# A change to a kernel

A Trainium2 kernel in raw Bass. Each change is traced through the code before it is run; then its result is given, and at the end why.

## The inputs

From the reference program:

~~~python
kernel_name = 'mk_flamingo_gated_d4_seqx_r8_634b9e'
~~~

The reference program's inputs, by name, type and shape:

~~~text
x: float32 [8, 128, 512]
ctx_4096: float32 [8, 128, 512]
pos_BxS2: int32 [8, 128]
mask_BxSxS2_ik0: int32 [8, 128, 128]
g_xattn: float32 [4]
g_ffn: float32 [4]
L0_xattn_Wq: float32 [1536, 512]
L0_xattn_Wk: float32 [384, 512]
L0_xattn_Wv: float32 [384, 512]
L0_xattn_Wo: float32 [512, 1536]
L0_ffn_W_base: float32 [512, 512]
L0_ffn_gate_W: float32 [8, 512]
L0_ffn_A: float32 [8, 8, 512]
L0_ffn_B: float32 [8, 512, 8]
L1_ffn_W_base: float32 [512, 512]
L1_ffn_b_base: float32 [512]
L1_ffn_enc0: float32 [32, 512]
L1_ffn_enc1: float32 [8, 512]
L1_ffn_coefs0: float32 [3, 512, 32]
L1_ffn_coefs1: float32 [3, 512, 8]
L1_ffn_mask0: bool [3, 512, 32]
L1_ffn_mask1: bool [3, 512, 8]
L2_xattn_Wq: float32 [512, 4096]
L2_xattn_Wk: float32 [512, 1024]
L2_xattn_Wv: float32 [512, 1024]
L2_xattn_Wo: float32 [4096, 512]
L2_ffn_W_base: float32 [512, 512]
L2_ffn_b_base: float32 [512]
L2_ffn_W_router: float32 [8, 512]
L2_ffn_lora_A: float32 [8, 16, 512]
L2_ffn_lora_B: float32 [8, 512, 16]
L3_xattn_Wq: float32 [4096, 512]
L3_xattn_Wk: float32 [1024, 512]
L3_xattn_Wv: float32 [1024, 512]
L3_xattn_Wd: float32 [512, 4096]
L3_ffn_W_base: float32 [512, 512]
L3_ffn_b_base: float32 [512]
L3_ffn_W_gate: float32 [8, 512]
L3_ffn_W_thr: float32 [512]
L3_ffn_b_thr: float32 [1]
L3_ffn_A_w: float32 [8, 16, 512]
L3_ffn_B_w: float32 [8, 512, 16]
~~~

## The kernel

This version passes the check below. Parts that the changes do not touch are left out, as marked.

~~~python
from contextlib import ExitStack
import numpy as np
import concourse.bass as bass
from concourse import mybir
from concourse.alu_op_type import AluOpType as ALU
F32 = mybir.dt.float32
F32R = mybir.dt.float32r
I32 = mybir.dt.int32
U8 = mybir.dt.uint8
ACT = mybir.ActivationFunctionType
X_AXIS = mybir.AxisListType.X
B, P, D = 8, 128, 512
T = B * P
C = D // P
HALF = 4
GH = 4
NE = 8
RAW = 5
# ... lines 19 to 26 stand in the diff
FF_NEXT = {1: "A2", 2: "A3"}
PROLOGUE, NOW, BEFORE = range(3)
class Layer:
    def __init__(self, name, groups, hd, sources, rope, gate):
        self.name, self.groups, self.hd, self.sources, self.rope, self.gate = name, groups, hd, sources, rope, gate
        fill = FILL_TWO if sources == 2 else FILL_ROPE
        self.fill = {b: fill[b if 3 <= b <= 6 else (b - 4) % 8] for b in range(8)}
# ... lines 34 to 40 stand in the diff
        self.tiles = self.first[8] + self.per_group * (groups - 1) + sum(len(self.fill[k]) for k in range(3))
    def kinds(self, want, b, pro):
        n = lambda k: sum(1 for kind, _ in self.fill[k] if kind in want)
# ... lines 44 to 50 left out
        base = self.kinds(want, b, when != NOW) + inside
        return base if when == PROLOGUE else self.kinds_group(want) * g + base
    def tile(self, g, b, k, when=NOW):
        base = (self.off[b] if when == NOW else self.first[b]) + k
# ... lines 55 to 69 left out
def build(nc, inp, out):
    ctx = ExitStack()
    with ctx:
        sem = lambda name: ctx.enter_context(nc.semaphore(name))
# ... lines 74 to 78 left out
        def at(name, shape, dt, offset):
            return nc.alloc_sbuf_tensor_at(name, shape, dt, offset=offset)
# ... lines 81 to 89 left out
        r_wq, r_wkv, r_wo = region(16384), region(8192), region(16384)
# ... lines 91 to 93 left out
        ot_hi = new("ot_hi", [P, GH * P], F32R)
        ot_lo = new("ot_lo", [P, GH * P], F32R)
# ... lines 96 to 117 left out
        assert cursor[0] <= nc.sbuf_usable_end
        Lq = [Layer("L0", 4, 96, 2, False, 0), Layer("L2", 8, 128, 1, True, 4), Layer("L3", 8, 128, 1, True, 6)]
        for L in Lq:
# ... lines 121 to 132 stand in the diff
            L.k_lo = at(f"k_lo{n}", [P, B, s, P], F32R, r_k + kv)
            L.v_hi = at(f"v_hi{n}", [P, B, s, hd], F32R, r_v)
            L.v_lo = at(f"v_lo{n}", [P, B, s, hd], F32R, r_v + vb)
            L.pt_hi = at(f"pt_hi{n}", [P, s, GH * P], F32R, r_pt)
            L.pt_lo = at(f"pt_lo{n}", [P, s, GH * P], F32R, r_pt + s * 2048)
# ... lines 138 to 148 left out
        FF = []
# ... lines 150 to 189 left out
        ps = ctx.enter_context(nc.psum_tensor("ps", [P, 8, 512], F32))
        S_BANK, T_BANK, O_BANK, Y_BANK = 2, 4, 6, 7
        for L in Lq:
# ... lines 193 to 216 left out
        raw_in = [sem(f"raw_in{i}") for i in range(RAW)]
        w_head = sem("w_head")
        w_done = sem("w_done")
# ... lines 220 to 254 left out
        FM = {0: 0, 2: 8, 3: 16}
        FB = {1: 0, 2: 1, 3: 2}
        def slot(base, n_static, n):
# ... lines 258 to 263 stand in the diff
        def triple(pe, dst, l_hi, l_lo, r_hi, r_lo, start, stop):
            pe.matmul(dst, l_hi, r_hi, start=start, stop=False)
            pe.matmul(dst, l_hi, r_lo, start=False, stop=False)
            return pe.matmul(dst, l_lo, r_hi, start=False, stop=stop)
        block = ctx.enter_context(nc.Block())
        @block.sync
# ... lines 270 to 296 stand in the diff
                if f >= 1:
                    if f >= 2:
                        sp.wait_ge(b_x, B * (f - 1))
                    sp.dma_start(bias[:], inp[f"F{f}_bias"].broadcast_to([P, D])).then_inc(b_in, 16)
                for c in range(C):
                    load_tile(base, c, 0, 0, inp[f"F{f}_w"][c], D)
                if f != 1:
                    load_tile(base, C, 0, 0, inp[f"F{f}_ag"], C * FF[f]["cols"])
                    load_tile(base, C + 1, 0, 0, inp[f"F{f}_b"], D, FF[f]["er"])
            sp.dma_start(consts[:], inp["consts"]).then_inc(cst_in, 16)
            for b in range(B):
                sp.dma_start(x[:, b, :], inp["x"][b]).then_inc(x_in[b // 2], 16)
            sp.dma_start(gates[:], inp["gates"].broadcast_to([P, 8])).then_inc(g_in, 16)
            sp.dma_start(bthr[:], inp["b_thr"].broadcast_to([P, 1])).then_inc(g_in, 16)
            for c in range(C):
                sp.dma_start(ct_raw[:, c, :], inp["ctx_t"][c]).then_inc(ct_in, 16)
# ... lines 313 to 315 left out
            sp.wait_ge(Lq[0].s_y, last)
            sp.dma_start(tab_raw[:], inp["rope2"]).then_inc(tab_in, 16)
            sp.dma_start(pos_i[:], inp["pos"].broadcast_to([P, T])).then_inc(pos_in, 16)
            sp.dma_start(four[:], inp["fourier"]).then_inc(four_in, 16)
            sp.dma_start(cf_in[:], inp["F1_coef"]).then_inc(four_in, 16)
            sp.dma_start(cm_in[:], inp["F1_mask"]).then_inc(four_in, 16)
            sp.dma_start(enc[:], inp["F1_enc"]).then_inc(four_in, 16)
            sp.dma_start(sel_in[:], inp["sel"]).then_inc(sel_dma, 16)
            sp.dma_start(spread_in[:], inp["spread"]).then_inc(sel_dma, 16)
            feed_forward(1)
            sp.wait_ge(oh_mm, C)
            sp.dma_start(mask_in[:], inp["mask"]).then_inc(m_in, 16)
            sp.dma_start(causal[:], inp["causal"]).then_inc(m_in, 16)
            attention(Lq[1])
            feed_forward(2)
            sp.wait_ge(Lq[1].s_rope, Lq[1].ready("KQ", Lq[1].groups - 1, 1))
            sp.dma_start(rot3[:], inp["rope3"]).then_inc(rot3_in, 16)
            attention(Lq[2])
            feed_forward(3)
            for b in range(B):
                sp.wait_ge(f_x, FN[3] + b + 1)
                sp.dma_start(out[b], x[:, b, :]).then_inc(out_done, 16)
            sp.wait_ge(out_done, 16 * B)
        @block.tensor
        def _(pe):
            def norm_transpose(phase, b):
# ... lines 342 to 345 left out
                for c in range(C):
                    mm = pe.transpose(ps[:, b % 2, c * P:(c + 1) * P], xn[:, b % 2, c * P:(c + 1) * P], ident)
                mm.then_inc(ln_t, 1)
            def attention(L, phase):
                base, hd, after = W_BASE[phase], L.hd, "F" + phase[1]
                def fillers(b, i, when=NOW, only=None):
                    half = L.half[b]
                    tok = slice(half * HALF * P, (half + 1) * HALF * P)
                    ahead = 0 if when == PROLOGUE or b < 3 else 1
                    for k, (kind, n) in enumerate(L.fill[b]):
                        if only is not None and k != only:
                            continue
                        t, bank = L.tile(i, b, k, when)
                        last_user = L.two_before(b, k, when)
                        if last_user:
                            pb, pk, pw = last_user
                            if L.fill[pb][pk][0] == "V":
                                pe.wait_ge(L.s_v, L.index("V", i, pb, pk, pw) + 1)
                            elif L.fill[pb][pk][0] == "W":
                                pe.wait_ge(L.s_w, L.index("W", i, pb, pk, pw) + 1)
                            elif L.rope:
                                pe.wait_ge(L.s_rope, L.index("KQ", i, pb, pk, pw) + 1)
                            else:
                                pe.wait_ge(L.s_qk, L.index("KQ", i, pb, pk, pw) + 1)
                        if kind == "V":
                            pe.wait_ge(L.s_w, L.index("V", i, b, k, when) + 1)
                            for j in range(HALF):
                                mm = pe.transpose(ps[:, bank, j * hd:(j + 1) * hd], vt[0:hd, j * P:(j + 1) * P],
                                                  ident[0:hd, 0:hd])
                            mm.then_inc(L.s_proj, 1)
                            continue
                        w = WEIGHT_ORDER[(kind, n) if kind == "Q" else kind]
# ... lines 378 to 389 stand in the diff
                    bank = S_BANK + (b % 2 if L.sources == 1 else 0)
                    pe.wait_ge(L.s_e, B * i + b + 1)
                    if b % HALF == 0:
                        pe.wait_ge(L.s_qk, L.ready("KQ", i, b // HALF))
                    for h in range(GH):
                        at_ = ps[:, bank + h * L.keys // 512, (h * L.keys) % 512:(h * L.keys) % 512 + L.keys]
                        mm = triple(pe, at_, L.q_hi[0:hd, h, b * P:(b + 1) * P], L.q_lo[0:hd, h, b * P:(b + 1) * P],
                                    L.k_hi[0:hd, b].rearrange("p s k -> p (s k)"),
                                    L.k_lo[0:hd, b].rearrange("p s k -> p (s k)"), True, True)
                    mm.then_inc(L.s_s, 1)
                def transposes(b, i):
                    pe.wait_ge(L.s_p, B * i + b + 1)
                    for h in range(GH):
                        for s in range(L.sources):
                            at_ = (h * L.sources + s) * P
                            mm = pe.transpose(ps[:, T_BANK + s, h * P:(h + 1) * P], probs[:, at_:at_ + P], ident)
                    mm.then_inc(L.s_t, 1)
                def heads_out(b, i):
                    pe.wait_ge(L.s_pt, B * i + b + 1)
                    if b % HALF == 0:
                        pe.wait_ge(L.s_v, L.ready("V", i, b // HALF))
                    for s in range(L.sources):
                        mm = triple(pe, ps[0:hd, O_BANK, :], L.v_hi[:, b, s], L.v_lo[:, b, s],
                                    L.pt_hi[:, s], L.pt_lo[:, s], s == 0, s == L.sources - 1)
                    mm.then_inc(L.s_o, 1)
                def out_proj(b, i):
# ... lines 416 to 426 stand in the diff
                        if b == 1:
                            transposes(0, i)
                        scores(b, i)
                        if b >= 2:
                            transposes(b - 1, i)
                        if b >= 2:
                            out_proj(b - 2, i)
                        if b >= 1:
                            heads_out(b - 1, i)
                        if last and b >= 5:
                            norm_transpose(after, b - 5)
                        if b < 3 or (not last and b < B - 1):
                            fillers(b, i)
                    if not last:
                        fillers(B - 1, i, only=0)
                    transposes(B - 1, i)
                    out_proj(B - 2, i)
                    heads_out(B - 1, i)
                    if not last:
                        fillers(B - 1, i, only=1)
                    out_proj(B - 1, i)
                    if last:
                        norm_transpose(after, B - 5)
                n = 0
                for b in range(3, 8):
                    for k in range(len(L.fill[b])):
                        if phase == "A0":
                            l1_keys(n)
                        fillers(b, 0, PROLOGUE, only=k)
# ... lines 456 to 463 stand in the diff
                er, phase = F["er"], f"F{f}"
                def products(b):
                    rows = slice(b * P, (b + 1) * P)
                    pe.wait_ge(ln_done, LNT[phase] + b + 1)
                    if b == 0:
                        pe.wait_ge(w_done, base + (C + 2 if er else C))
                    if er:
                        if b >= 2:
                            pe.wait_ge(f_tdone, FM[f] + b - 1)
                        for c in range(C):
                            mm = triple(pe, ps[:, 2 + b % 2, 0:F["cols"]], xt_hi[:, c, rows], xt_lo[:, c, rows],
                                        F["ag_hi"][:, c], F["ag_lo"][:, c], c == 0, c == C - 1)
                        mm.then_inc(f_h, 1)
                    if b >= 4:
                        pe.wait_ge(f_x, FN[f] + b - 3)
                    for c in range(C):
                        mm = triple(pe, ps[:, 4 + b % 4, :], xt_hi[:, c, rows], xt_lo[:, c, rows],
                                    wt_hi[:, c], wt_lo[:, c], c == 0, c == C - 1 and not er)
                    if not er:
                        mm.then_inc(f_y, 1)
# ... lines 484 to 498 left out
            def l1_keys(s):
                if s <= B:
                    if s < B:
# ... lines 502 to 505 left out
                        for c in range(C):
                            mm = pe.transpose(ps[:, 2 + b % 2, c * P:(c + 1) * P],
                                              probs[:, b % 2 * D + c * P:b % 2 * D + (c + 1) * P], ident)
                        mm.then_inc(k_t, 1)
                    if s >= 1:
# ... lines 511 to 514 left out
                        for c in range(C):
                            mm = triple(pe, ps[:, 4 + b % 2, 0:P], kt_hi[:, b % 2, c], kt_lo[:, b % 2, c],
# ... lines 517 to 519 left out
            def l1_denominators():
                pe.wait_ge(sel_done, 1)
                for b in range(B):
                    pe.wait_ge(a_done, b + 1)
                    pe.matmul(ps[0:B * 8, 2, :], sel[:, b], e_hi[:, b], start=b == 0, stop=False)
                    mm = pe.matmul(ps[0:B * 8, 2, :], sel[:, b], e_lo[:, b], start=False, stop=b == B - 1)
# ... lines 526 to 540 left out
            def rope_tables():
                pe.wait_ge(tab_done, 1)
                for c in range(C):
                    pe.wait_ge(oh, c + 1)
                    for t in range(2):
                        for half in range(2):
                            bank, tok = 4 + 2 * t + half, slice(half * 512, (half + 1) * 512)
# ... lines 548 to 588 left out
        def _(v):
# ... lines 590 to 601 left out
            def norm_rows(phase, b):
# ... lines 603 to 608 left out
                v.tensor_scalar(xn[:, b % 2], x[:, b], mv[:, b % 2, 0:1], rstd[:, b % 2:b % 2 + 1],
                                ALU.subtract, ALU.mult).then_inc(ln_xn, 1)
            def norm_tail(phase, b):
                n = LNT[phase] + b
                v.wait_ge(ln_head, n + 1)
                cols = slice(b * P, (b + 1) * P)
                v.tensor_tensor(xt_lo[:, :, cols], ps[:, b % 2, :].rearrange("p (c t) -> p c t", c=C),
                                xt_hi[:, :, cols], ALU.subtract).then_inc(ln_done, 1)
# ... lines 617 to 623 left out
            def attention(L, phase):
                hd, after = L.hd, "F" + phase[1]
                def evacuate(b, k, i, when=NOW):
                    kind, n = L.fill[b][k]
                    half = L.half[b]
                    batches = slice(half * HALF, (half + 1) * HALF)
                    t, bank = L.tile(i, b, k, when)
                    if kind == "W":
                        return
                    if kind == "V":
                        v.wait_ge(L.s_v_head, L.index("V", i, b, k, when) + 1)
                        v.tensor_tensor(L.v_lo[:, batches, n],
                                        ps[:, bank, 0:HALF * hd].rearrange("p (b d) -> p b d", b=HALF),
                                        L.v_hi[:, batches, n], ALU.subtract).then_inc(L.s_v, 1)
                        return
                    m = L.index("KQ", i, b, k, when)
                    if not L.rope:
# ... lines 641 to 650 stand in the diff
                    if when != PROLOGUE or m >= 1:
                        v.wait_ge(L.s_rsum, m)
                    if when != PROLOGUE or m >= 2:
                        v.wait_ge(L.s_qk, m - 1)
# ... lines 655 to 657 left out
                    if L.name == "L2":
                        tok = slice(half * 512, (half + 1) * 512)
# ... lines 660 to 666 left out
                def row_max(b, i):
                    bank = S_BANK + (b % 2 if L.sources == 1 else 0)
# ... lines 669 to 685 left out
                def pt_tail(b, i):
                    v.wait_ge(L.s_pt_head, B * i + b + 1)
                    v.tensor_tensor(L.pt_lo[:], ps[:, T_BANK:T_BANK + L.sources, :], L.pt_hi[:],
# ... lines 689 to 695 stand in the diff
                                           in1=x[:, b], op0=ALU.mult, op1=ALU.add).then_inc(L.s_x, 1)
                def group(i, last):
                    for b in range(B):
                        if b == 1:
                            pt_tail(0, i)
                        if last and b == 3:
                            evacuate(b - 1, len(L.fill[b - 1]) - 1, i)
                        row_max(b, i)
                        if b >= 2:
                            pt_tail(b - 1, i)
                        if b >= 1 and (not last or b < 3):
                            evacuate(b - 1, len(L.fill[b - 1]) - 1, i)
                        if b >= 2:
                            residual(b - 2, i)
                        row_sum(b, i)
                        if b >= 1:
                            ot_tail(b - 1, i)
                        if b < 3 or (not last and b < B - 1):
                            for k in range(len(L.fill[b]) - 1):
                                evacuate(b, k, i)
                        if last and b >= 3:
                            v.wait_ge(L.s_x, B * i + b - 1)
                            norm_step(after, b - 3)
                    pt_tail(B - 1, i)
                    if not last and L.rope:
                        evacuate(B - 1, 0, i)
                    residual(B - 2, i)
                    ot_tail(B - 1, i)
                    if not last and not L.rope:
                        evacuate(B - 1, 0, i)
                    if not last:
                        evacuate(B - 1, 1, i)
                    residual(B - 1, i)
                v.sem_inc(L.s_x, 1)
                n = 0
                for b in range(3, 8):
                    for k in range(len(L.fill[b])):
                        n += 1
# ... lines 734 to 741 stand in the diff
                er, bank = FF[f]["er"], 2 + b % 2
                m = FM[f] + b
                logits = ps[:, bank, er:er + NE]
# ... lines 745 to 767 left out
            def threshold_gate(f, b):
                er, bank = FF[f]["er"], 2 + b % 2
                m = FM[f] + b
                v.wait_ge(f_h, m + 1)
                v.tensor_reduce(thr[:, 0:1], ps[:, bank, er:er + NE], X_AXIS, ALU.max, negate=True).then_inc(f_nmax, 1)
# ... lines 773 to 785 left out
            def weigh(f, b):
                er, bank, m = FF[f]["er"], 2 + b % 2, FM[f] + b
# ... lines 788 to 878 left out
            for c in range(C):
                v.wait_ge(ct_head, c + 1)
                v.tensor_tensor(ct_lo[:, c], ct_raw[:, c], ct_hi[:, c], ALU.subtract).then_inc(ct_done, 1)
# ... lines 882 to 898 left out
        def _(act):
            def norm_head(phase, b):
                n = LNT[phase] + b
                act.wait_ge(ln_t, n + 1)
                act.copy(xt_hi[:, :, b * P:(b + 1) * P],
                         ps[:, b % 2, :].rearrange("p (c t) -> p c t", c=C)).then_inc(ln_head, 1)
            def weight_head(base, n_static, per_loop, i, dst, cols, parts=P):
                s = raw_ready(act, base, n_static, per_loop, i)
                act.copy(dst, raw[0:parts, s, 0:cols]).then_inc(w_head, 1)
# ... lines 908 to 916 stand in the diff
                    t, bank = L.tile(i, b, k, when)
                    m, a = L.index("KQ", i, b, k, when), L.index("KQ", 0, b, k, when) % 2
                    if kind == "W":
                        act.wait_ge(L.s_proj, t + 1)
                        act.copy(vt[0:hd], ps[0:hd, bank, :]).then_inc(L.s_w, 1)
                        return
                    if kind == "V":
                        act.wait_ge(L.s_proj, t + 1)
                        act.copy(L.v_hi[:, half * HALF:(half + 1) * HALF, n],
                                 ps[:, bank, 0:HALF * hd].rearrange("p (b d) -> p b d", b=HALF)
                                 ).then_inc(L.s_v_head, 1)
# ... lines 928 to 933 stand in the diff
                    if L.rope:
                        act.wait_ge(L.s_rsum, m + 1)
                        src = rope_a[:, a]
                    else:
                        act.wait_ge(L.s_proj, t + 1)
                        src = ps[0:hd, bank, :]
                    act.copy(dst, src.rearrange("p (b t) -> p b t", b=HALF)).then_inc(L.s_qk_head, 1)
                def exps(b, i):
                    bank = S_BANK + (b % 2 if L.sources == 1 else 0)
                    act.wait_ge(L.s_nb, B * i + b + 1)
                    for h in range(GH):
                        at_ = h * L.keys
                        e = act.activation(probs[:, at_:at_ + L.keys],
                                           ps[:, bank + at_ // 512, at_ % 512:at_ % 512 + L.keys], ACT.Exp,
# ... lines 948 to 950 left out
                def pt_head(b, i):
                    act.wait_ge(L.s_t, B * i + b + 1)
# ... lines 953 to 959 stand in the diff
                            pt_head(b - 1, i)
                        late = b == 0 or not last or b <= 3
                        early = (b == 0 or not L.rope or L.fill[(b - 1) % 8][-1][0] == "W" or last and b == 3)
                        if late and early:
                            head((b - 1) % 8, len(L.fill[(b - 1) % 8]) - 1, i, NOW if b else BEFORE)
                        if L.rope and (b == 1 or b == 5 and not last):
                            head(b - 1, 0, i)
                        exps(b, i)
                        if late and not early:
                            head((b - 1) % 8, len(L.fill[(b - 1) % 8]) - 1, i, NOW if b else BEFORE)
                        if b >= 1:
                            o_head(b - 1, i)
                        if b < 3 or (not last and b < B - 1):
                            for k in range(len(L.fill[b]) - 1):
                                if not (L.rope and b % HALF == 0):
# ... lines 975 to 985 stand in the diff
                            weight_head(W_BASE[after], b - 4, 0, 0, wt_hi[:, b - 4], D)
                        if last and b >= 5:
                            norm_head(after, b - 5)
                    pt_head(B - 1, i)
                    o_head(B - 1, i)
# ... lines 991 to 997 stand in the diff
                n = 0
                for b in range(3, 8):
                    for k in range(len(L.fill[b])):
                        if (b, k) != (7, len(L.fill[7]) - 1):
                            n += 1
# ... lines 1003 to 1010 stand in the diff
                if F["er"]:
                    weight_head(base, C, 0, 0, F["ag_hi"][:].rearrange("p c n -> p (c n)"), C * F["cols"])
                    weight_head(base, C + 1, 0, 0, F["lb_hi"][0:F["er"]], D, F["er"])
            def feed_forward(f):
                F, phase = FF[f], f"F{f}"
                er = F["er"]
                for s in range(FF_START[f], B + 12 if f in FF_NEXT else B + 8):
# ... lines 1018 to 1028 left out
                    if er and 7 <= s < B + 7:
                        b = s - 7
                        act.wait_ge(f_t, FM[f] + b + 1)
                        act.copy(hwt_hi[0:er], ps[0:er, 2 + b % 2, 256:384]).then_inc(f_thead, 1)
# ... lines 1033 to 1050 left out
            def l1_attention():
# ... lines 1052 to 1067 left out
                act.copy(sin2[:], ps[:, 6:8, :].rearrange("p a b -> p (a b)")).then_inc(rot_out, 1)
                act.wait_ge(a_rec, 1)
                act.copy(ot_hi[0:B * 8], vt[0:B * 8]).then_inc(a_rhead, 1)
                for b in range(B):
# ... lines 1072 to 1074 left out
                    act.copy(probs[:, b % 2 * D:(b % 2 + 1) * D], ps[:, b % 2, :]).then_inc(a_copy, 1)
# ... lines 1076 to 1085 left out
            for c in range(C):
                act.copy(ct_hi[:, c], ct_raw[:, c]).then_inc(ct_head, 1)
# ... lines 1088 to 1100 left out
        def _(gp):
            def norm_rstd(phase, b):
                n = LN[phase] + b
                gp.wait_ge(ln_var, n + 1)
                if n >= 2:
                    gp.wait_ge(ln_xn, n - 1)
                gp.tensor_tensor(rstd[:, b % 2:b % 2 + 1], ve[:, b % 2:b % 2 + 1], minus_half[:],
# ... lines 1108 to 1125 stand in the diff
                    m, a = rotated(b, k, i, when)
                    gp.wait_ge(L.s_rope, m + 1)
                    gp.tensor_tensor(rope_a[:, a], rope_a[:, a], rope_b[:], ALU.add).then_inc(L.s_rsum, 1)
                def tail(b, k, i, when=NOW):
                    m, a = rotated(b, k, i, when)
                    kind, n = L.fill[b][k]
                    half = L.half[b]
                    if kind == "K":
                        lo, hi = (w[:, half * HALF:(half + 1) * HALF, n].rearrange("p b t -> p (b t)")
                                  for w in (L.k_lo, L.k_hi))
                    else:
                        lo, hi = (w[:, n, half * HALF * P:(half + 1) * HALF * P] for w in (L.q_lo, L.q_hi))
                    gp.wait_ge(L.s_qk_head, m + 1)
                    gp.tensor_tensor(lo, rope_a[:, a], hi, ALU.subtract).then_inc(L.s_qk, 1)
                def normalise(b, i):
                    gp.wait_ge(L.s_rs, B * i + b + 1)
# ... lines 1142 to 1144 left out
                def group(i, last):
                    for b in range(B):
                        late = L.rope and (b == 0 or not last or b <= 3)
                        pb = (b - 1) % 8
                        late = late and L.fill[pb][-1][0] != "W"
                        if late:
                            add_up(pb, len(L.fill[pb]) - 1, i, NOW if b else BEFORE)
                        if late and (b == 0 or last and b == 3):
# ... lines 1153 to 1159 stand in the diff
                            tail(pb, len(L.fill[pb]) - 1, i)
                        if L.rope and (not last or b < 3):
                            for k, (kind, _) in enumerate(L.fill[b][:-1]):
                                if kind in "KQ":
                                    add_up(b, k, i)
# ... lines 1165 to 1180 stand in the diff
                        for k, (kind, _) in enumerate(L.fill[b]):
# ... lines 1182 to 1189 stand in the diff
                if f == 1:
                    for c in range(C):
                        weight_tail(base, c, 0, 0, wt_lo[:, c], wt_hi[:, c], D)
                if F["er"]:
                    weight_tail(base, C, 0, 0, F["ag_lo"][:].rearrange("p c n -> p (c n)"),
                                F["ag_hi"][:].rearrange("p c n -> p (c n)"), C * F["cols"])
# ... lines 1196 to 1208 left out
            def add_bias(f, b):
                if b == 0:
                    gp.wait_ge(b_tg, FB[f] + 1)
                gp.wait_ge(ln_xn, LN[f"F{f}"] + b + 1)
                gp.tensor_tensor(x[:, b], x[:, b], bias[:], ALU.add).then_inc(b_x, 1)
            def own(ins):
                links[0] += 1
                ins.then_inc(pchain, 1)
                gp.wait_ge(pchain, links[0])
            links = [0]
            def l1_preparations():
                gp.wait_ge(pos_in, 16)
# ... lines 1221 to 1227 left out
                gp.wait_ge(four_in, 64)
# ... lines 1229 to 1232 left out
                for b in range(B):
                    ins = gp.tensor_tensor(kvs[:, b].rearrange("p (g e) -> p g e", e=16),
# ... lines 1235 to 1286 left out
def kernel(**inputs):
# ... lines 1288 to 1291 left out
    a = {k: _np.asarray(v) for k, v in inputs.items()}
    def proj_tiles(wq, wk, wv, hd, groups):
        q = wq.reshape(C, P, groups, GH, hd).transpose(2, 3, 1, 0, 4).reshape(groups, GH, P, C * hd)
# ... lines 1295 to 1300 stand in the diff
    arr["x"] = a["x"]
    arr["ctx"] = a["ctx_4096"]
    arr["ctx_t"] = a["ctx_4096"].reshape(T, C, P).transpose(1, 2, 0)
    arr["pos"] = a["pos_BxS2"].reshape(1, T)
# ... lines 1305 to 1312 stand in the diff
    arr["L3_out"] = a["L3_xattn_Wd"].T.reshape(8, GH, 128, D)
    for f in range(4):
        arr[f"F{f}_w"] = a[f"L{f}_ffn_W_base"].T.reshape(C, P, D)
        if f >= 1:
            arr[f"F{f}_bias"] = a[f"L{f}_ffn_b_base"].reshape(1, D)
    lora = {0: ("L0_ffn_A", "L0_ffn_gate_W", "L0_ffn_B"), 2: ("L2_ffn_lora_A", "L2_ffn_W_router", "L2_ffn_lora_B"),
            3: ("L3_ffn_A_w", "L3_ffn_W_gate", "L3_ffn_B_w")}
    for f, (la, lg, lb) in lora.items():
        cols = [a[la].reshape(-1, D).T, a[lg].T]
# ... lines 1322 to 1325 left out
    rows = lambda w: w.reshape(3, C, P, -1).transpose(2, 1, 0, 3)
# ... lines 1327 to 1339 left out
~~~

## The check

Each version is built for the chip and then run in the instruction-level simulator with its race detector on. The run must end, and the outputs must be finite and agree with the reference within bounds. A version can fail by a data race, a semaphore race, a deadlock, NaN or inf, wrong values, a read of memory that it has not written, or a refusal by the build. The simulator fills memory that was never written with NaN and refuses most reads of bytes that still belong to an earlier tile.

## Change 1, to the kernel above

~~~diff
--- before.py
+++ after.py
@@ -19,8 +19,8 @@
 RAW_COLS = C * (P + NE + 2)
 LN_EPS = 1e-5
 FILL_ROPE = {3: [("K", 0), ("Q", 0)], 4: [("Q", 1), ("W", 0)], 5: [("V", 0), ("Q", 2)], 6: [("Q", 3)]}
-FILL_TWO = {3: [("K", 0), ("Q", 0)], 4: [("Q", 1), ("W", 0)], 5: [("V", 0), ("K", 1), ("Q", 2)],
-            6: [("W", 1), ("Q", 3), ("V", 1)]}
+FILL_TWO = {3: [("K", 0), ("Q", 0)], 4: [("Q", 1), ("W", 0)], 5: [("V", 0), ("K", 1)],
+            6: [("W", 1), ("Q", 2), ("V", 1)]}
 WEIGHT_ORDER = {("Q", 0): 0, "K": 1, ("Q", 1): 2, "W": 3, ("Q", 2): 4, ("Q", 3): 5}
 SPLIT_AT = {1: [0], 2: [1, 2], 3: [3, 4], 4: [5]}
 FF_START = {0: 5, 1: 0, 2: 5, 3: 5}
@@ -34,7 +34,11 @@
         self.half = {b: 0 if 3 <= b <= 6 else 1 for b in range(8)}
         self.scale = float(hd) ** -0.5
         self.keys = sources * P
-        self.weight_tiles = 10 * groups
+        self.packed = hd < P
+        self.chunks = GH * hd // P
+        self.proj_tiles = self.chunks + 2
+        self.per_loop = self.proj_tiles + self.chunks
+        self.weight_tiles = self.per_loop * groups
         self.first = {b: sum(len(self.fill[k]) for k in range(3, b)) for b in range(3, 9)}
         self.off = {b: self.first[8] + sum(len(self.fill[k]) for k in range(b)) for b in range(8)}
         self.per_group = sum(len(f) for f in self.fill.values())
@@ -121,12 +125,12 @@
             n, hd, s = L.name, L.hd, L.sources
             kv = B * s * P * 4
             vb = B * s * hd * 4
-            L.wq_hi = at(f"wq_hi{n}", [P, GH, C, hd], F32R, r_wq)
-            L.wq_lo = at(f"wq_lo{n}", [P, GH, C, hd], F32R, r_wq + 8192)
+            L.wq_hi = at(f"wq_hi{n}", [P, L.chunks, C, P], F32R, r_wq)
+            L.wq_lo = at(f"wq_lo{n}", [P, L.chunks, C, P], F32R, r_wq + 8192)
             L.wkv_hi = at(f"wkv_hi{n}", [P, 2, C, hd], F32R, r_wkv)
             L.wkv_lo = at(f"wkv_lo{n}", [P, 2, C, hd], F32R, r_wkv + 4096)
-            L.wo_hi = at(f"wo_hi{n}", [P, GH, D], F32R, r_wo)
-            L.wo_lo = at(f"wo_lo{n}", [P, GH, D], F32R, r_wo + 8192)
+            L.wo_hi = at(f"wo_hi{n}", [P, L.chunks, D], F32R, r_wo)
+            L.wo_lo = at(f"wo_lo{n}", [P, L.chunks, D], F32R, r_wo + 8192)
             L.q_hi = at(f"q_hi{n}", [P, GH, T], F32R, r_q)
             L.q_lo = at(f"q_lo{n}", [P, GH, T], F32R, r_q + 16384)
             L.k_hi = at(f"k_hi{n}", [P, B, s, P], F32R, r_k)
@@ -258,6 +262,10 @@
             s = (base + n_static) % RAW
             return s, n
         def raw_ready(engine, base, n_static, per_loop, i):
+            if isinstance(i, int):
+                k = base + n_static + per_loop * i
+                engine.wait_ge(raw_in[k % RAW], 16 * (k // RAW + 1))
+                return k % RAW
             k = base + n_static
             engine.wait_ge(raw_in[k % RAW], 16 * (k // RAW + 1) + 16 * (per_loop // RAW) * i)
             return k % RAW
@@ -270,27 +278,38 @@
         def _(sp):
             def load_tile(base, n_static, per_loop, i, src, cols, parts=P):
                 k = base + n_static
+                if isinstance(i, int):
+                    k, i = k + per_loop * i, 0
                 if k >= RAW:
                     sp.wait_ge(w_done, k - RAW + 1 + per_loop * i)
                 sp.dma_start(raw[0:parts, k % RAW, 0:cols], src).then_inc(raw_in[k % RAW], 16)
             def attention(L):
                 base, wp, wo = W_BASE["A" + L.name[1]], inp[L.name + "_proj"], inp[L.name + "_out"]
-                for t in range(6):
-                    if L.name == "L0" and t == RAW:
+                pick = lambda w, i, t: w[i, t] if isinstance(i, int) else w[bass.ts(i, 1), t][0]
+                def proj_tile(t, i, n_static, per_loop, g):
+                    if L.packed and t in (1, 3):
+                        load_tile(base, n_static, per_loop, i, pick(inp[L.name + "_kv"], g, t // 2), C * L.hd)
+                    elif L.packed:
+                        load_tile(base, n_static, per_loop, i, pick(wp, g, t // 2), C * P)
+                    else:
+                        load_tile(base, n_static, per_loop, i, pick(wp, g, t), C * P)
+                for t in range(L.proj_tiles):
+                    if L.name == "L0" and t == L.proj_tiles - 1:
                         for b in range(B):
                             sp.dma_start(cn_raw[:, b], inp["ctx"][b]).then_inc(cn_in[b // 4], 16)
-                    load_tile(base, t, 0, 0, wp[0, t], C * L.hd)
+                    proj_tile(t, 0, t, 0, 0)
                 def group(i, last):
-                    for h in range(GH):
-                        load_tile(base, 6 + h, 10, i, wo[bass.ts(i, 1), h][0] if not isinstance(i, int) else wo[i, h],
-                                  D, L.hd)
+                    for h in range(L.chunks):
+                        load_tile(base, L.proj_tiles + h, L.per_loop, i, pick(wo, i, h), D)
                     if not last:
-                        for t in range(6):
-                            load_tile(base, 10 + t, 10, i,
-                                      wp[bass.ts(i + 1, 1), t][0] if not isinstance(i, int) else wp[i + 1, t],
-                                      C * L.hd)
-                with sp.Fori(0, L.groups - 1) as i:
-                    group(i, False)
+                        for t in range(L.proj_tiles):
+                            proj_tile(t, i, L.per_loop + t, L.per_loop, i + 1)
+                if L.packed:
+                    for g in range(L.groups - 1):
+                        group(g, False)
+                else:
+                    with sp.Fori(0, L.groups - 1) as i:
+                        group(i, False)
                 group(L.groups - 1, True)
             def feed_forward(f):
                 base = W_BASE[f"F{f}"]
@@ -378,12 +397,13 @@
                         if when == PROLOGUE:
                             pe.wait_ge(w_done, base + w + 1)
                         else:
-                            pe.wait_ge(w_done, (i + ahead) * 10 + (base + w + 1))
+                            pe.wait_ge(w_done, (i + ahead) * L.per_loop + (base + w + 1))
                         src_hi, src_lo = (xt_hi, xt_lo) if kind == "Q" or n == 1 else (ct_hi, ct_lo)
                         w_hi, w_lo = {"Q": (L.wq_hi[:, n], L.wq_lo[:, n]), "K": (L.wkv_hi[:, 0], L.wkv_lo[:, 0]),
                                       "W": (L.wkv_hi[:, 1], L.wkv_lo[:, 1])}[kind]
+                        rows = P if kind == "Q" else hd
                         for c in range(C):
-                            mm = triple(pe, ps[0:hd, bank, :], w_hi[:, c, :], w_lo[:, c, :],
+                            mm = triple(pe, ps[0:rows, bank, :], w_hi[:, c, :], w_lo[:, c, :],
                                         src_hi[:, c, tok], src_lo[:, c, tok], c == 0, c == C - 1)
                         mm.then_inc(L.s_proj, 1)
                 def scores(b, i):
@@ -416,11 +436,11 @@
                     pe.wait_ge(L.s_ot, B * i + b + 1)
                     pe.wait_ge(L.s_x, B * i + b + 1)
                     if b == 0:
-                        pe.wait_ge(w_done, base + 10 + 10 * i)
-                    for h in range(GH):
-                        mm = triple(pe, ps[:, Y_BANK, :], ot_hi[0:hd, h * P:(h + 1) * P],
-                                    ot_lo[0:hd, h * P:(h + 1) * P], L.wo_hi[0:hd, h], L.wo_lo[0:hd, h],
-                                    h == 0, h == GH - 1)
+                        pe.wait_ge(w_done, base + L.per_loop + L.per_loop * i)
+                    for h in range(L.chunks):
+                        mm = triple(pe, ps[:, Y_BANK, :], ot_hi[:, h * P:(h + 1) * P],
+                                    ot_lo[:, h * P:(h + 1) * P], L.wo_hi[:, h], L.wo_lo[:, h],
+                                    h == 0, h == L.chunks - 1)
                     mm.then_inc(L.s_y, 1)
                 def group(i, last):
                     for b in range(B):
@@ -456,8 +476,12 @@
                         n += 1
                 if phase == "A0":
                     pe.wait_ge(k_sum, B)
-                with pe.Fori(0, L.groups - 1) as i:
-                    group(i, False)
+                if L.packed:
+                    for g in range(L.groups - 1):
+                        group(g, False)
+                else:
+                    with pe.Fori(0, L.groups - 1) as i:
+                        group(i, False)
                 group(L.groups - 1, True)
             def feed_forward(f):
                 F, base = FF[f], W_BASE[f"F{f}"]
@@ -641,10 +665,13 @@
                         v.wait_ge(L.s_qk_head, m + 1)
                         if kind == "K":
                             hi, lo = (w[0:hd, batches, n] for w in (L.k_hi, L.k_lo))
-                        else:
-                            hi, lo = (w[0:hd, n, half * HALF * P:(half + 1) * HALF * P]
-                                      .rearrange("p (b t) -> p b t", b=HALF) for w in (L.q_hi, L.q_lo))
-                        v.tensor_tensor(lo, ps[0:hd, bank, :].rearrange("p (b t) -> p b t", b=HALF), hi,
+                            v.tensor_tensor(lo, ps[0:hd, bank, :].rearrange("p (b t) -> p b t", b=HALF), hi,
+                                            ALU.subtract).then_inc(L.s_qk, 1)
+                            return
+                        tok = slice(half * HALF * P, (half + 1) * HALF * P)
+                        v.tensor_tensor(L.q_lo[0:hd, n, tok], ps[0:hd, bank, :], L.q_hi[0:hd, n, tok], ALU.subtract)
+                        part = slice((P - hd) * n, (P - hd) * (n + 1))
+                        v.tensor_tensor(L.q_lo[part, GH - 1, tok], ps[hd:P, bank, :], L.q_hi[part, GH - 1, tok],
                                         ALU.subtract).then_inc(L.s_qk, 1)
                         return
                     v.wait_ge(L.s_proj, t + 1)
@@ -689,7 +716,15 @@
                                     ALU.subtract).then_inc(L.s_pt, 1)
                 def ot_tail(b, i):
                     v.wait_ge(L.s_o_head, B * i + b + 1)
-                    v.tensor_tensor(ot_lo[0:hd], ps[0:hd, O_BANK, :], ot_hi[0:hd], ALU.subtract).then_inc(L.s_ot, 1)
+                    whole = L.chunks * P
+                    ins = v.tensor_tensor(ot_lo[0:hd, 0:whole], ps[0:hd, O_BANK, 0:whole], ot_hi[0:hd, 0:whole],
+                                          ALU.subtract)
+                    if L.packed:
+                        for c in range(L.chunks):
+                            part, cols = slice((P - hd) * c, (P - hd) * (c + 1)), slice(c * P, (c + 1) * P)
+                            ins = v.tensor_tensor(ot_lo[hd:P, cols], ps[part, O_BANK, whole:], ot_hi[hd:P, cols],
+                                                  ALU.subtract)
+                    ins.then_inc(L.s_ot, 1)
                 def residual(b, i):
                     v.wait_ge(L.s_y, B * i + b + 1)
                     v.scalar_tensor_tensor(out=x[:, b], in0=ps[:, Y_BANK, :], scalar=tg[:, L.gate:L.gate + 1],
@@ -734,8 +769,12 @@
                         if phase == "A0":
                             l1_keys(n)
                         evacuate(b, k, 0, PROLOGUE)
-                with v.Fori(0, L.groups - 1) as i:
-                    group(i, False)
+                if L.packed:
+                    for g in range(L.groups - 1):
+                        group(g, False)
+                else:
+                    with v.Fori(0, L.groups - 1) as i:
+                        group(i, False)
                 group(L.groups - 1, True)
                 v.wait_ge(L.s_x, B * L.groups + 1)
             def top2_gate(f, b):
@@ -908,9 +947,9 @@
             def attention(L, phase):
                 base, hd, after = W_BASE[phase], L.hd, "F" + phase[1]
                 def proj_weight(t, i, n_static, per_loop):
-                    dst = {0: L.wq_hi[:, 0], 1: L.wkv_hi[:, 0], 2: L.wq_hi[:, 1], 3: L.wkv_hi[:, 1],
-                           4: L.wq_hi[:, 2], 5: L.wq_hi[:, 3]}[t]
-                    weight_head(base, n_static, per_loop, i, dst.rearrange("p c d -> p (c d)"), C * hd)
+                    dst = L.wkv_hi[:, t // 2] if t in (1, 3) else L.wq_hi[:, {0: 0, 2: 1, 4: 2, 5: 3}[t]]
+                    weight_head(base, n_static, per_loop, i, dst.rearrange("p c d -> p (c d)"),
+                                C * (hd if t in (1, 3) else P))
                 def head(b, k, i, when=NOW):
                     kind, n = L.fill[b][k]
                     half = L.half[b]
@@ -928,6 +967,13 @@
                         return
                     if kind == "K":
                         dst = L.k_hi[0:hd, half * HALF:(half + 1) * HALF, n]
+                    elif L.packed:
+                        tok = slice(half * HALF * P, (half + 1) * HALF * P)
+                        part = slice((P - hd) * n, (P - hd) * (n + 1))
+                        act.wait_ge(L.s_proj, t + 1)
+                        act.copy(L.q_hi[0:hd, n, tok], ps[0:hd, bank, :])
+                        act.copy(L.q_hi[part, GH - 1, tok], ps[hd:P, bank, :]).then_inc(L.s_qk_head, 1)
+                        return
                     else:
                         dst = L.q_hi[0:hd, n, half * HALF * P:(half + 1) * HALF * P].rearrange(
                             "p (b t) -> p b t", b=HALF)
@@ -953,7 +999,13 @@
                     act.copy(L.pt_hi[:], ps[:, T_BANK:T_BANK + L.sources, :]).then_inc(L.s_pt_head, 1)
                 def o_head(b, i):
                     act.wait_ge(L.s_o, B * i + b + 1)
-                    act.copy(ot_hi[0:hd], ps[0:hd, O_BANK, :]).then_inc(L.s_o_head, 1)
+                    whole = L.chunks * P
+                    ins = act.copy(ot_hi[0:hd, 0:whole], ps[0:hd, O_BANK, 0:whole])
+                    if L.packed:
+                        for c in range(L.chunks):
+                            part = slice((P - hd) * c, (P - hd) * (c + 1))
+                            ins = act.copy(ot_hi[hd:P, c * P:(c + 1) * P], ps[part, O_BANK, whole:])
+                    ins.then_inc(L.s_o_head, 1)
                 def group(i, last):
                     for b in range(B):
                         if b >= 1:
@@ -975,11 +1027,12 @@
                                     head(b, k, i)
                         if b == 0:
                             act.wait_ge(L.s_x, B * i + 1)
-                            for h in range(GH):
-                                weight_head(base, 6 + h, 10, i, L.wo_hi[0:hd, h], D, hd)
+                            for h in range(L.chunks):
+                                weight_head(base, L.proj_tiles + h, L.per_loop, i, L.wo_hi[:, h], D)
                         elif not last:
                             for t in SPLIT_AT.get(b, []):
-                                proj_weight(t, i, 10 + t, 10)
+                                if t < L.proj_tiles:
+                                    proj_weight(t, i, L.per_loop + t, L.per_loop)
                         if last and b >= 4:
                             if b == 4:
                                 act.wait_ge(L.s_proj, L.tiles)
@@ -991,7 +1044,7 @@
                     if not last:
                         head(B - 1, 0, i)
                 act.sem_inc(L.s_e, 2 // L.sources)
-                for t in range(6):
+                for t in range(L.proj_tiles):
                     proj_weight(t, 0, t, 0)
                 if phase == "A0":
                     l1_keys(0)
@@ -1003,8 +1056,12 @@
                             if phase == "A0":
                                 l1_keys(n)
                             head(b, k, 0, PROLOGUE)
-                with act.Fori(0, L.groups - 1) as i:
-                    group(i, False)
+                if L.packed:
+                    for g in range(L.groups - 1):
+                        group(g, False)
+                else:
+                    with act.Fori(0, L.groups - 1) as i:
+                        group(i, False)
                 group(L.groups - 1, True)
             def ff_weights(f):
                 F, base = FF[f], W_BASE[f"F{f}"]
@@ -1108,18 +1165,21 @@
                                  ALU.pow).then_inc(ln_rstd, 1)
             def weight_tail(base, n_static, per_loop, i, lo, hi, cols, parts=P):
                 k = base + n_static
+                if isinstance(i, int):
+                    k, i = k + per_loop * i, 0
                 gp.wait_ge(w_head, k + 1 + per_loop * i)
                 gp.tensor_tensor(lo, raw[0:parts, k % RAW, 0:cols], hi, ALU.subtract).then_inc(w_done, 1)
             def attention(L, phase):
                 base, hd, after = W_BASE[phase], L.hd, "F" + phase[1]
                 def proj_weight(t, i, n_static, per_loop):
-                    lo, hi = {0: (L.wq_lo[:, 0], L.wq_hi[:, 0]), 1: (L.wkv_lo[:, 0], L.wkv_hi[:, 0]),
-                              2: (L.wq_lo[:, 1], L.wq_hi[:, 1]), 3: (L.wkv_lo[:, 1], L.wkv_hi[:, 1]),
-                              4: (L.wq_lo[:, 2], L.wq_hi[:, 2]), 5: (L.wq_lo[:, 3], L.wq_hi[:, 3])}[t]
+                    if t in (1, 3):
+                        lo, hi = L.wkv_lo[:, t // 2], L.wkv_hi[:, t // 2]
+                    else:
+                        lo, hi = (w[:, {0: 0, 2: 1, 4: 2, 5: 3}[t]] for w in (L.wq_lo, L.wq_hi))
                     weight_tail(base, n_static, per_loop, i, lo.rearrange("p c d -> p (c d)"),
-                                hi.rearrange("p c d -> p (c d)"), C * hd)
+                                hi.rearrange("p c d -> p (c d)"), C * (hd if t in (1, 3) else P))
                 def wo_tail(h, i):
-                    weight_tail(base, 6 + h, 10, i, L.wo_lo[0:hd, h], L.wo_hi[0:hd, h], D, hd)
+                    weight_tail(base, L.proj_tiles + h, L.per_loop, i, L.wo_lo[:, h], L.wo_hi[:, h], D)
                 def rotated(b, k, i, when):
                     return L.index("KQ", i, b, k, when), L.index("KQ", 0, b, k, when) % 2
                 def add_up(b, k, i, when=NOW):
@@ -1153,7 +1213,7 @@
                             tail(pb, len(L.fill[pb]) - 1, i, NOW if b else BEFORE)
                         normalise(b, i)
                         if b == 1:
-                            wo_tail(GH - 1, i)
+                            wo_tail(L.chunks - 1, i)
                         if L.rope and (b == 1 or b == 5 and not last):
                             tail(b - 1, 0, i)
                         if late and b >= 1 and not (last and b == 3):
@@ -1165,16 +1225,17 @@
                                     if b % HALF:
                                         tail(b, k, i)
                         if b == 0:
-                            for h in range(GH - 1):
+                            for h in range(L.chunks - 1):
                                 wo_tail(h, i)
                         elif not last:
                             for t in SPLIT_AT.get(b, []):
-                                proj_weight(t, i, 10 + t, 10)
+                                if t < L.proj_tiles:
+                                    proj_weight(t, i, L.per_loop + t, L.per_loop)
                         if last and b >= 4:
                             weight_tail(W_BASE[after], b - 4, 0, 0, wt_lo[:, b - 4], wt_hi[:, b - 4], D)
                         if last and b >= 3:
                             norm_rstd(after, b - 3)
-                for t in range(6):
+                for t in range(L.proj_tiles):
                     proj_weight(t, 0, t, 0)
                 if L.rope:
                     for b in range(3, 8):
@@ -1182,8 +1243,12 @@
                             if kind in "KQ" and (b, k) != (7, len(L.fill[7]) - 1):
                                 add_up(b, k, 0, PROLOGUE)
                                 tail(b, k, 0, PROLOGUE)
-                with gp.Fori(0, L.groups - 1) as i:
-                    group(i, False)
+                if L.packed:
+                    for g in range(L.groups - 1):
+                        group(g, False)
+                else:
+                    with gp.Fori(0, L.groups - 1) as i:
+                        group(i, False)
                 group(L.groups - 1, True)
             def ff_weights(f):
                 F, base = FF[f], W_BASE[f"F{f}"]
@@ -1295,6 +1360,12 @@
         k = wk.reshape(C, P, groups, hd).transpose(2, 1, 0, 3).reshape(groups, 1, P, C * hd)
         v = wv.reshape(C, P, groups, hd).transpose(2, 1, 0, 3).reshape(groups, 1, P, C * hd)
         return _np.concatenate([q[:, 0:1], k, q[:, 1:2], v, q[:, 2:4]], 1)
+    def packed_heads(w, axis):
+        w = _np.moveaxis(w, axis, 0)
+        g, rest = GH * 96, w.shape[1:]
+        w = w.reshape((4, GH, 96) + rest)
+        own, shared = w[:, :GH - 1], w[:, GH - 1].reshape((4, GH - 1, 32) + rest)
+        return _np.moveaxis(_np.concatenate([own, shared], 2).reshape((4 * g,) + rest), 0, axis)
     def chunked(w):
         return w.reshape(C, P, -1).transpose(1, 0, 2).reshape(P, -1)
     arr = dict(shape_constants())
@@ -1305,8 +1376,11 @@
     arr["mask"] = a["mask_BxSxS2_ik0"].transpose(1, 0, 2)
     arr["gates"] = _np.stack([a["g_xattn"], a["g_ffn"]], 1).reshape(1, 8)
     arr["b_thr"] = a["L3_ffn_b_thr"].reshape(1, 1)
-    arr["L0_proj"] = proj_tiles(a["L0_xattn_Wq"].T, a["L0_xattn_Wk"].T, a["L0_xattn_Wv"].T, 96, 4)
-    arr["L0_out"] = a["L0_xattn_Wo"].T.reshape(4, GH, 96, D)
+    arr["L0_proj"] = packed_heads(a["L0_xattn_Wq"].T, 1).reshape(C, P, 4, GH - 1, P).transpose(
+        2, 3, 1, 0, 4).reshape(4, GH - 1, P, C * P)
+    arr["L0_kv"] = _np.stack([a["L0_xattn_Wk"].T.reshape(C, P, 4, 96), a["L0_xattn_Wv"].T.reshape(C, P, 4, 96)], 3
+                             ).transpose(2, 3, 1, 0, 4).reshape(4, 2, P, C * 96)
+    arr["L0_out"] = packed_heads(a["L0_xattn_Wo"].T, 0).reshape(4, GH - 1, P, D)
     arr["L2_proj"] = proj_tiles(a["L2_xattn_Wq"], a["L2_xattn_Wk"], a["L2_xattn_Wv"], 128, 8)
     arr["L2_out"] = a["L2_xattn_Wo"].reshape(8, GH, 128, D)
     arr["L3_proj"] = proj_tiles(a["L3_xattn_Wq"].T, a["L3_xattn_Wk"].T, a["L3_xattn_Wv"].T, 128, 8)
~~~

### Trace

1. Inventory, in diff order.
 - FILL_TWO drops Q3 and moves Q2 from b=5 to b=6.
 - Layer gains packed, chunks, proj_tiles, per_loop and weight_tiles.
 - wq_hi/lo become [P, chunks, C, P]; wo_hi/lo become [P, chunks, D].
 - raw_ready, load_tile and weight_tail get an int path (raw slots, raw_in, w_done, w_head).
 - SP: pick and proj_tile, with L0_kv as a new DRAM input. The L0 group loop is unrolled on all five engines.
 - PE: Q tiles write P rows, out_proj runs over chunks with 128 rows, and w_done factors become per_loop.
 - DVE: Q evacuation in two ops, ot_tail in up to four. ACT: the same split in head and o_head.
 - ACT and GpSimd: weight tile loops use proj_tiles and chunks, with SPLIT_AT guarded.
 - Host: packed_heads, L0_proj, L0_kv, L0_out.

2. Numbers. L0: hd=96, chunks = 4*96//128 = 3, proj_tiles 5, per_loop 8, weight_tiles 32. L2/L3: chunks 4, proj_tiles 6, per_loop 10, 80 tiles, as before. wq_hi for L0 is 3*4*128*4 = 6144 bytes, under the 8192 offset of wq_lo. wo_hi is 3*512*4 = 6144, also under 8192. No allocation grows.

3. Host layout. packed_heads on Wq.T: axis 1 goes first, (1536,512) becomes (4,4,96,512). own is (4,3,96,512), shared is (4,3,32,512), and their concatenation is (4,3,128,512). Chunk n thus holds head n in rows 0..95 and head 3's dims 32n..32n+31 in rows 96..127. The reshape (C,P,4,3,P).transpose(2,3,1,0,4) gives [g, chunk, p, c, col], matching "p c d". L0_kv: stack at axis 3 gives (C,P,4,2,96), then [g, 2, P, C*96]; index 0 is K and 1 is V, and proj_tile uses t//2 for t=1,3. L0_out has the same row packing. Lines after 1389 that declare the inputs are not printed.

4. Weight order. SP loads t=0..4 as Q0,K,Q1,V,Q2. WEIGHT_ORDER gives 0,1,2,3,4 for those. The PE wait (i+ahead)*8+base+w+1: for i=0, b=3, K0, it is 8+0+1+1 = 10, tile index 9 = n_static 8+1. It matches. out_proj waits base+8+8i; wo tiles are 8i+5..8i+7. For i=3 the wait is 32. It matches.

5. Do the raw slots line up now that 8 is no multiple of 5? All L0 calls carry int i: i=1, h=0 gives k=13, slot 3, ACT wait 16*(13//5+1)=48. SP for k=13 waits w_done>=9, meaning tile 8 (same slot 3) is finished. GpSimd folds per_loop*i into k and reads slot 3 behind w_head>=14. Last: k=31, slot 1, wait 112. F0 then begins at 32 if W_BASE sums weight_tiles (that line is not shown). L2's register path moves by 10 = 2*RAW, so the static slot and 32*i hold for any base.

6. Can a raw wait cycle? Tile 8i+12 at ACT b=3 needs w_done>=8i+8, given by wo_tail(2) at GpSimd b=1 after normalise(1), which depends on ACT work at b=1. ACT's order is wo 5,6,7, then tile 8 at b=1, 9,10 at b=2, 11,12 at b=3; GpSimd follows the same order, wo_tail(2) preceding tile 8. No cycle.

7. Does a moved use still finish before its weights are overwritten? Half 1 in the group: b=0 Q1,W0; b=1 V0,K1; b=2 W1,Q2,V1.
 - K weights are rewritten by ACT at b=2. K1 is now last in fill[1]; ACT's head(1,1) comes earlier in b=2 (not L.rope makes early true) and waits s_proj.
 - Q2 weights are rewritten at b=3. head(2,1) at the end of ACT's b=2 waited on Q2's s_proj.
 - W weights at b=3 follow head(2,0), which waited on W1.
 - Q0 at b=1 follows the BEFORE head at b=0.
 GpSimd's lo writes wait w_head, so they inherit these.

8. Tile banks. Per group 18 tiles, even; prologue 2+2+2+3+2 = 11. tiles = 11+18*3+7 = 72 = 4*18. Nine tiles per half is odd, but the rope fill already has seven. The bodies of two_before, index and ready are left out; their inputs are fill tables. Waits: b=2 Q2's bank was K1's, whose DVE evacuation is at b=2 before residual(0) and needs only ACT's early head. b=3 K0 follows Q2, evacuated at DVE b=2. V1 waits s_w from head(2,0). No cycle shows.

9. l1_keys interleave. PE now calls n=0..10, ACT 0..10, DVE's prologue loop 1..11. PE needs s up to B=8, so its nine steps still run. The ACT and DVE bodies are not printed; two further steps remain.

10. Q evacuation. Tile n writes ps[0:128, bank]. ACT copies rows 0..95 to q_hi[0:96,n] and rows 96..127 to q_hi[32n:32n+32,3]. Starts are 0,32,64,96 with at most 32 partitions after a nonzero start. Only the second copy increments. Does DVE see the first? The Trainium skill's TensorE page names ACT and DVE strict FIFO, and its VectorE page says each DVE op drains before the next starts. The second op never reads the first's result, so the stale-read warning on same-engine read-after-write does not bite; that wording concerns visibility to the next op. For the first write to be public when the second's increment fires, in-order completion is needed. exps similarly issues four activations into probs against a once-per-b s_e count, though its increment line is not shown. This remains the main doubt.

11. DVE operands: in0 PSUM start 96, in1 SBUF start 32n, output 32n. There is one PSUM input and one SBUF input. The compiler back end's start comparison covers SBUF inputs, and the hang rule needs two SBUF tensor inputs, so neither applies. ACT and DVE on one bank are separated by s_qk_head; PE reuse is separated by s_qk.

12. Is all of q[0:96,3] written before scores? Parts 0..31, 32..63, 64..95 come from Q0,Q1,Q2, and scores waits ready("KQ") at b=0 and 4. Is it overwritten too soon? Half 0 parts come from fillers(3) after scores(3) in PE order; half 1 from fillers(7) after scores(7). That closes it.

13. Output side. whole = 384. Head c sits in columns 128c; head 3 in 384..511, rows 32c copied to ot[96:128, 128c:]. out_proj reads ot[:,0:384], every byte written. PE's heads_out(b) follows out_proj(b-1), which waits s_ot, so bank 6 and ot_hi are free for ACT. The increment moved to the last op on each engine. For hd=128, whole = 512 and one op remains, as before. PSUM accumulation starts with start=True over all four quadrants for the 128-row Q tiles.

14. Weighing. No certain fault was found. The riskiest access is ACT's write of q_hi[part, GH-1, tok] from bank rows 96..127, closed by `.then_inc(L.s_qk_head, 1)` on the later copy and scores' ready wait. Residual risk lies in the multi-op increments and in unseen index helpers. The forecast is a pass.

Verdict before the run: it passes the check (chance of passing: 83 in 100).

### Result

The version passed the check. It also gave the right result on a Trainium2 chip.

## Why change 1 passed

A near version failed with a data race:

~~~text
RaceCondition: Single-core race (core 0)
READ(raw_54) without proper synchronization with prior op WRITE(raw_54) that updates raw_in0 to 64, but this READ only waited on raw_in0 >= 48. The prior op is SDMA packets on HWDGE queue of SP (qSPDynamicHW) engines 0,1,2,3,4,5,6,7,8,9,10,11,12,13,14,15 (#38 on engine 0).
Prior Instruction I-229 :  SP DMACopy wait:S[w_done]>=11 out=[dt.float32@raw_54_set:[[2760, 128], [1, 512]]] in=[dt.float32@in_L0_out_set+327680:[[512, 128], [1, 512]]] queue=qSPDynamicHW mode=Copy oob_is_err=True cce_op=AluOpType.bypass single_packet=False ant_dge_precooked=True  update:S[raw_in0]+=16
[cut]
~~~

From that version to this one:

~~~diff
--- before.py
+++ after.py
@@ -1166,4 +1166,6 @@
             def weight_tail(base, n_static, per_loop, i, lo, hi, cols, parts=P):
                 k = base + n_static
+                if isinstance(i, int):
+                    k, i = k + per_loop * i, 0
                 gp.wait_ge(w_head, k + 1 + per_loop * i)
                 gp.tensor_tensor(lo, raw[0:parts, k % RAW, 0:cols], hi, ALU.subtract).then_inc(w_done, 1)
~~~

It holds because all users of a `raw` slot agree on it. L0's `per_loop` is now 8, no multiple of `RAW` = 5, so a tile's slot changes from group to group. `load_tile`, `raw_ready` and `weight_tail` each add `per_loop * i` before taking `k % RAW`.

The near version lacks the lines `if isinstance(i, int):` and `k, i = k + per_loop * i, 0` in `weight_tail`. Its `w_head` threshold is unchanged, but the slot is not. In group 1, `wo_tail(0, 1)` has n_static 5 and reads slot 0, while its tile 13 lies in slot 3.

The message fits. Source offset 327680 = 5 * 128 * 512 is group 1, chunk 2, which is tile 15: slot 0, `w_done` >= 11, `raw_in0` to 64. The reader has only 48 behind it, which covers tile 10. It is not named; it is likely GpSimd's tile 13 subtraction, whose wait `w_head` >= 14 reaches only that far through ACT. Without the race it would also subtract from another tile's data (not run).

The old kernel was safe because 10 is two whole rings of 5, and L2 and L3 still use that. The deciding rule, that wait and slot must name the same tile, comes from the code; the message confirms the missing order.

The trace in hindsight. The forecast was right. Step 5 decided it: it asked about 8 against 5 and noted that "GpSimd folds per_loop*i into k", the very lines the near version lacks. Its values recount: tile 13 in slot 3 with 48, tile 31 in slot 1 with 112.

Step 1 is false in a detail: "Layer gains packed, chunks, proj_tiles, per_loop and weight_tiles". `weight_tiles` already existed as `10 * groups`; for L0 it falls from 40 to 32.

Steps 3, 5, 8, 9 and 10 rested partly on left-out lines. The passes, in the simulator and on the chip, settle for the tested runs step 10's doubt about one increment after two copies, and the unseen index helpers and `l1_keys` bodies.

To carry over. When a change makes the tiles per loop trip no multiple of the ring size, check that the loader and every reader on every engine derive the slot, not just the semaphore threshold, from the full tile index.
